# A change to a kernel

A Trainium2 kernel in raw Bass. Each change is traced through the code before it is run; then its result is given, and at the end why.

## The inputs

From the reference program:

~~~python
kernel_name = 'mk_seq_postln_d2_jaxref_r8_89d953'
~~~

The reference program's inputs, by name, type and shape:

~~~text
L0_attn_x: float32 [32, 256, 128]
L0_attn_w_qkv: float32 [384, 128]
L0_attn_w_out: float32 [128, 128]
L0_attn_b_out: float32 [128]
L0_ffn_W_fc: float32 [512, 128]
L0_ffn_ln_w: float32 [512]
L0_ffn_ln_b: float32 [512]
L0_ffn_W_proj: float32 [128, 512]
L1_attn_ln_g: float32 [128]
L1_attn_ln_b: float32 [128]
L1_attn_W_kv: float32 [128, 256]
L1_attn_W_x: float32 [16, 16]
L1_attn_W_xa: float32 [16, 16]
L1_attn_W_out: float32 [128, 128]
L1_ffn_w_gate: int32 [384, 128]
L1_ffn_w_up: int32 [384, 128]
L1_ffn_w_down: int32 [128, 384]
~~~

## The kernel

This version passes the check below. Parts that the changes do not touch are left out, as marked.

~~~python
import numpy as np
import concourse.bass as bass
from concourse import mybir
from contextlib import ExitStack
FP32 = mybir.dt.float32
BF16 = mybir.dt.bfloat16
INT32 = mybir.dt.int32
ALU = mybir.AluOpType
ACT = mybir.ActivationFunctionType
AX = mybir.AxisListType
P = 128
D = 128
TOK = 256
TILES = TOK // P
HEADS = 16
HD = D // HEADS
PAIRS = HEADS // 2
# ... lines 18 to 22 left out
RUNS = ((0, 3), (3, 2), (5, 1))
HEAD_ROWS = SLOTS * HD
PAIR_ROWS = 2 * HEAD_ROWS
# ... lines 26 to 31 stand in the diff
    def plus(self, k):
        n = self.odd + k
        return Batch(self.half + n // 2 if n // 2 else self.half, n % 2)
    def number(self):
        return self.half * 2 + self.odd if self.odd else self.half * 2
def wait(eng, sem, count):
    if isinstance(count, int) and count <= 0:
        return
    eng.wait_ge(sem, count)
def wait_apart(eng, sem, count):
    if not isinstance(count, int):
        count = eng.to_reg(count)
        eng.wait_ge(sem, 1)
    wait(eng, sem, count)
def steps(eng, n, ahead, behind, step):
    def peeled(i):
        step(Batch(i // 2, i % 2), lambda k: 0 <= i + k < n)
    start = max(2, behind + behind % 2)
    end = start + (n - ahead - start) // 2 * 2
    for i in range(-ahead, start):
        peeled(i)
    with eng.Fori(start // 2, end // 2) as half:
        step(Batch(half, 0), lambda k: True)
        step(Batch(half, 1), lambda k: True)
    for i in range(end, n + behind):
        peeled(i)
def times(i, k, n):
    if isinstance(i.half, int):
        return max(0, min(n, 2 * i.half + i.odd + k + 1))
    assert i.odd + k + 1 > -2, "a loop's first step is 2 or later, and no wait is for less than one"
    return i.half * 2 + (i.odd + k + 1)
def rope_tables():
    inv = (1.0 / 10000.0 ** (np.arange(0, HD, 2, dtype=np.float32) / HD)).astype(np.float32)
    angle = np.outer(np.arange(TOK, dtype=np.float32), inv).astype(np.float32)
    table = np.zeros((2, HD, PAIRS, 2, TOK), np.float32)
# ... lines 67 to 70 left out
class Core:
    def __init__(self, nc, ctx, n):
        self.nc, self.ctx, self.n = nc, ctx, n
# ... lines 74 to 79 stand in the diff
        self.w0_qk = sb("w0_qk", [P, 2, 2, D])
        self.w0_v = sb("w0_v", [P, D])
        self.w0_out = sb("w0_out", [P, D])
        self.b0_out = sb("b0_out", [P, D])
# ... lines 84 to 86 left out
        self.cols = sb("cols", [P, 10])
        self.w1_kv = sb("w1_kv", [P, 2, D])
        self.w1_qk = sb("w1_qk", [P, D])
        self.w1_out = sb("w1_out", [P, D])
        self.mix = sb("mix", [P, HEADS, D])
# ... lines 92 to 94 left out
        self.zeros = sb("zeros", [P, TOK])
# ... lines 96 to 98 left out
        self.k_stack = [sb(f"k_stack{k}", [P, PAIRS, TOK], BF16) for k in range(2)]
        self.q_stack = [sb(f"q_stack{k}", [P, 2, PAIRS, TOK], BF16) for k in range(2)]
    def sb(self, name, shape, dt=FP32):
        return self.ctx.enter_context(self.nc.sbuf_tensor(name, shape, dt))
    def sem(self, name):
        return self.ctx.enter_context(self.nc.semaphore(name))
def prepare(nc, core, w):
    bank = core.bank
    with ExitStack() as ctx:
        def sb(name, shape, dt=FP32):
            return ctx.enter_context(nc.sbuf_tensor(name, shape, dt))
        def sem(name):
            return core.sem(name)
# ... lines 112 to 144 left out
        with nc.Block() as block:
            @block.sync
            def _(sp):
                sp.dma_start(raw_qkv[:, :, :], w["w_qkv"].rearrange("(t e) d -> e t d", e=D)).then_inc(load_attn, 16)
                sp.dma_start(raw_out[:, :], w["w_out0"]).then_inc(load_attn, 16)
                sp.dma_start(raw_fc[:, :, :], w["w_fc"].rearrange("(c p) d -> p c d", p=P)).then_inc(load_ffn0, 16)
                sp.dma_start(raw_proj[:, :, :], w["w_proj"].rearrange("p (c d) -> p c d", c=4)).then_inc(load_ffn0, 16)
# ... lines 152 to 157 stand in the diff
                act.dma_start(raw_rows[4:8, :], w["ln_b"].rearrange("(c p) -> c p", p=P)).then_inc(load_rest, 16)
                act.dma_start(raw_rows[8:9, :], w["ln_g1"].rearrange("(a p) -> a p", a=1)).then_inc(load_rest, 16)
# ... lines 160 to 166 left out
            def _(pool):
                pool.memset(core.ident[:, :], 0.0).then_inc(ident_step, 1)
# ... lines 169 to 238 left out
            def _(pe):
# ... lines 240 to 251 left out
                for k in range(2):
                    pe.wait_ge(ternary_ready, k + 1)
                    for c in range(4):
                        last = pe.transpose(bank[2 + k][:, c * D:(c + 1) * D], ternary[:, k, c, :], core.ident[:, :])
                    last.then_inc(ffn0_turned, 1)
                pe.wait_ge(scaled_ready, 1)
                for k in range(3):
                    for c in range(3):
                        last = pe.transpose(bank[4 + k][:, c * D:(c + 1) * D], scaled[:, k, c, :], core.ident[:, :])
                last.then_inc(ffn1_turned, 1)
def attention(nc, core, layer, x_dram, scratch):
    n = core.n
    first = layer == 0
    sides = 2 if first else 1
    scale = float(1.0 / np.sqrt(np.float32(HD))) if first else 1.0
    half_heads = HEADS // 2
# ... lines 268 to 270 left out
    m0, m1 = core.bank[6], core.bank[7]
    groups = HEADS // 4
    with ExitStack() as ctx:
        def sb(name, shape, dt=FP32):
            return ctx.enter_context(nc.sbuf_tensor(f"{name}_{layer}", shape, dt))
# ... lines 276 to 282 stand in the diff
        rest = sb("rest", [P, sides, TOK])
        parts = sb("parts", [P, 3, sides, TOK], BF16)
# ... lines 285 to 297 stand in the diff
            heads_t = [sb(f"heads_t{k}", [P, groups, TOK]) for k in range(2)]
            recips = sb("recips", [P, 2, TILES, half_heads])
            o = sb("o", [P, TILES, D])
        else:
            v_in = sb("v_in", [P, TILES, D])
            values = [sb(f"values{k}", [P, TILES, HEADS, D + 1]) for k in range(2)]
            recips = sb("recips", [P, 2, TILES])
# ... lines 305 to 311 stand in the diff
        qk_taken = sem("qk_taken")
        exact_ready = sem("exact_ready")
        part0_ready = sem("part0_ready")
        rest_ready = sem("rest_ready")
# ... lines 316 to 319 left out
        stacked = [sem(f"stacked{k}") for k in range(2)]
        v_in_psum = sem("v_in_psum")
        v_taken = sem("v_taken")
# ... lines 323 to 326 left out
        shift_rows_ready = sem("shift_rows_ready")
        shifted = [sem(f"shifted{k}") for k in range(2)]
        s_in_psum = sem("s_in_psum")
# ... lines 330 to 332 left out
        heads_in_psum = sem("heads_in_psum")
        recips_ready = sem("recips_ready")
        o_ready = sem("o_ready")
# ... lines 336 to 338 left out
        added_ready = sem("added_ready")
        y_ready = sem("y_ready")
# ... lines 341 to 367 stand in the diff
                        for s, m in RUNS:
                            k = K_PART[s]
                            src = parts[:, k:k + 1, sides - 1, :]
                            if m > 1:
                                src = src.broadcast_to([P, m, TOK])
                            sp.dma_start(scratch[0, s:s + m, :, :].rearrange("s r n -> r s n"), src).then_inc(parts_written, 16)
# ... lines 374 to 407 stand in the diff
                        wait(pool, pv_done, times(i, -1, n) * HEADS)
                        for t in range(TILES):
                            pool.tensor_tensor(values[b.odd][:, t, :, 0:D], core.mix[:, :, :],
                                               v_in[:, t, :].unsqueeze(1).broadcast_to([P, HEADS, D]),
                                               op=ALU.mult).then_inc(values_ready, 1)
                    if on(-1):
                        pool.wait_ge(moments_ready, times(i, -1, n) * TILES)
                        pool.tensor_tensor(shifted_var[:, :], moments[:, :, 1], core.ln_shift[:, 0, :], op=ALU.add).then_inc(var_ready, 1)
                        pool.wait_ge(var_ready, times(i, -1, n))
                        pool.tensor_tensor(rstd[:, :], shifted_var[:, :], core.minus_half[:, 0, :], op=ALU.pow).then_inc(rstd_ready, 1)
                def split(i):
                    zeros = core.zeros[:, :].unsqueeze(1).broadcast_to([P, sides, TOK])
# ... lines 420 to 424 left out
                    pool.tensor_tensor(parts[:, 0, :, :], exact[:, :, :], zeros, op=ALU.add).then_inc(part0_ready, 1)
                    pool.wait_ge(part0_ready, times(i, 2, n))
                    pool.tensor_tensor(rest[:, :, :], exact[:, :, :], parts[:, 0, :, :], op=ALU.subtract).then_inc(rest_ready, 1)
                    pool.wait_ge(rest_ready, times(i, 2, n))
                    pool.tensor_tensor(parts[:, 1, :, :], rest[:, :, :], zeros, op=ALU.add).then_inc(part1_ready, 1)
                    pool.wait_ge(part1_ready, times(i, 2, n))
                    pool.tensor_tensor(parts[:, 2, :, :], rest[:, :, :], parts[:, 1, :, :], op=ALU.subtract).then_inc(parts_ready, 1)
                steps(pool, n, 2, 1, step)
            @block.scalar
            def _(act):
                def shift_rows_out(b, hf):
# ... lines 436 to 465 stand in the diff
                                wait(act, pv_done, times(i, -1, n) * groups)
                                act.activation(values[b.odd][:, :, :, 0:HD],
                                               m1[:, 0:TOK].rearrange("p (t h d) -> p t h d", t=TILES, d=HD),
                                               ACT.Copy).then_inc(v_taken, 1)
# ... lines 470 to 480 stand in the diff
                                wait(act, pv_done, i.number() * groups + (s // 4 - 1))
                            if not first:
# ... lines 483 to 489 stand in the diff
                    dve.wait_ge(recips_ready, b.number() * HEADS + (h + 1))
                    wait(dve, pv_taken, (b.number() * HEADS + h) * TILES)
                    for t in range(TILES):
                        part = pv[h % 2][:, t * (D + 1):t * (D + 1) + D]
                        if h == 0:
                            dve.tensor_scalar(o_sum[b.odd][:, t, :], part, recips[:, h % 2, t:t + 1], None,
                                              ALU.mult).then_inc(pv_taken, 1)
                        else:
                            dve.scalar_tensor_tensor(o_sum[b.odd][:, t, :], part, recips[:, h % 2, t:t + 1],
                                                     o_sum[b.odd][:, t, :], op0=ALU.mult, op1=ALU.add).then_inc(pv_taken, 1)
                def recip_head(b, h):
                    dve.wait_ge(pv_done, b.number() * HEADS + (h + 1))
                    sums = pv[h % 2][:, 0:TILES * (D + 1)].rearrange("p (t c) -> p t c", t=TILES)[:, :, D]
                    dve.reciprocal(recips[:, h % 2, :], sums).then_inc(recips_ready, 1)
                def step(i, on):
                    for s in range(HEADS):
                        lagged, h = (i, s - 3) if s >= 3 else (i.plus(-1), s + HEADS - 3)
                        summing = not first and (on(0) if s >= 3 else on(-1))
                        if summing:
                            recip_head(lagged, h)
                        if on(1):
                            b = i.plus(1)
                            hf, col = s // half_heads, s % 2 * 4 + s // 2 % 4
                            dve.wait_ge(max_in_psum, b.number() * HEADS + (s + 1))
                            dve.tensor_reduce(shifts[:, :, hf, col], s1[s % 2][:, :].rearrange("p (t n) -> p t n", t=TILES),
# ... lines 515 to 563 stand in the diff
                    else:
                        dve.memset(v[:, :, :, D:D + 1], 1.0).then_inc(ones_ready, 1)
                if first:
# ... lines 567 to 573 stand in the diff
                    pe.wait_ge(max_done, b.number() * HEADS + half_heads * (hf + 1))
                    for t in range(TILES):
                        last = pe.transpose(m0[:, :].bitcast(BF16)[0:half_heads, t * P:(t + 1) * P], shifts[:, t, hf, :],
                                            core.ident_bf[:, :])
                    last.then_inc(shifts_in_psum, 1)
                def products_by_group(b, g):
                    if g == 0:
                        pe.wait_ge(v_taken, b.number() + 1)
                    pe.wait_ge(exp_done, b.number() * HEADS + 4 * (g + 1))
                    wait(pe, pv_taken, b.number() * groups + (g - 1))
                    for t in range(TILES):
                        for a in range(4):
                            h = 4 * g + a
                            last = pe.matmul(pv[g % 2][VW * a:VW * (a + 1), 0:TOK], values[b.odd][:, t, h, :],
                                             probs[:, h % RING, t, :], start=(t == 0), stop=(t == TILES - 1),
                                             skip_group_check=True)
                    last.then_inc(pv_done, 1)
                def products_of_head(b, h):
                    if h == 0:
                        pe.wait_ge(values_ready, b.number() * TILES + TILES)
                    pe.wait_ge(exp_done, b.number() * HEADS + (h + 1))
                    wait(pe, pv_taken, (b.number() * HEADS + (h - 1)) * TILES)
                    for q in range(TILES):
                        for t in range(TILES):
                            last = pe.matmul(pv[h % 2][:, q * (D + 1):(q + 1) * (D + 1)], probs[:, h % RING, t, q * P:(q + 1) * P],
                                             values[b.odd][:, t, h, :], start=(t == 0), stop=(t == TILES - 1))
# ... lines 600 to 663 stand in the diff
                            else:
                                pe.wait_ge(pv_taken, times(i, -1, n) * (HEADS * TILES))
                                wait(pe, v_taken, times(i, 1, n))
                                wait(pe, y_ready, times(i, -2, n))
                            for t in range(TILES):
# ... lines 669 to 687 stand in the diff
                                pe.wait_ge(shifted[s // half_heads], b.number() * 32 + 32)
                            wait(pe, exp_done, b.number() * HEADS + (s - 1))
                            for t in range(TILES):
                                last = pe.matmul(s2[s % 2][:, t * TOK:(t + 1) * TOK],
                                                 core.k_stack[b.odd][0:SHIFT_ROW + 1, s // 2, t * P:(t + 1) * P],
                                                 core.q_stack[b.odd][0:SHIFT_ROW + 1, s % 2, s // 2, :], start=True, stop=True)
                            last.then_inc(s_in_psum, 1)
                        if on(1):
                            b = i.plus(1)
                            if s % half_heads == 0:
                                pe.wait_ge(stacked[s // half_heads], b.number() * 64 + 64)
                            wait(pe, max_done, b.number() * HEADS + (s - 1))
                            for t in range(TILES):
                                last = pe.matmul(s1[s % 2][:, t * TOK:(t + 1) * TOK],
                                                 core.q_stack[b.odd][0:PAIR_ROWS, s % 2, s // 2, t * P:(t + 1) * P],
# ... lines 703 to 708 stand in the diff
                            if on(0):
                                products_of_head(i, s - 2)
# ... lines 711 to 717 stand in the diff
    xt_bank, out_bank = core.bank[0], core.bank[5]
    up_banks = (core.bank[1:3], core.bank[6:8])
    turn_banks = core.bank[3:5]
    with ExitStack() as ctx:
        def sb(name, shape, dt=FP32):
            return ctx.enter_context(nc.sbuf_tensor(f"{name}_f0", shape, dt))
        def sem(name):
            return core.sem(f"{name}_f0")
        x_in = [sb(f"x_in{k}", [P, TILES, D]) for k in range(2)]
        x_t = [sb(f"x_t{k}", [P, TOK]) for k in range(2)]
# ... lines 728 to 735 left out
        x_loaded = [sem(f"x_loaded{k}") for k in range(2)]
        xt_in_psum = sem("xt_in_psum")
        xt_ready = sem("xt_ready")
# ... lines 739 to 744 left out
        y_ready = sem("y_ready")
        y_scaled_ready = sem("y_scaled_ready")
        x_ready = sem("x_ready")
# ... lines 748 to 755 left out
                dve.bn_aggr(moments[:, t, :], stats[:, t, :]).then_inc(sems["moments"], 1)
# ... lines 757 to 759 left out
                def step(i, on):
                    if on(4):
                        b = i.plus(4)
                        wait_apart(sp, xt_in_psum, times(i, 2, n))
                        sp.dma_start(x_in[b.odd][:, :, :], core.x_all[:, b.number(), :, :]).then_inc(x_loaded[b.odd], 16)
# ... lines 765 to 767 left out
                def step(i, on):
                    if on(2):
                        pool.wait_ge(h_sems["moments"], times(i, 2, n) * TILES)
                        pool.tensor_tensor(h_var[:, :], h_moments[:, :, 1], core.ln_shift[:, 0, :], op=ALU.add).then_inc(h_sems["var"], 1)
                        pool.wait_ge(h_sems["var"], times(i, 2, n))
                        pool.tensor_tensor(h_rstd[:, :], h_var[:, :], core.minus_half[:, 0, :], op=ALU.pow).then_inc(h_sems["rstd"], 1)
                    if on(0):
                        pool.wait_ge(y_sems["moments"], times(i, 0, n) * TILES)
                        pool.tensor_tensor(y_scaled[:, :, :], y_moments[:, :, 1].unsqueeze(1).broadcast_to([P, 2, TILES]),
                                           core.ln_scale[:, :, :], op=ALU.mult).then_inc(y_scaled_ready, 1)
                        pool.wait_ge(y_scaled_ready, times(i, 0, n))
                        pool.tensor_tensor(y_var[:, :, :], y_scaled[:, :, :], core.ln_shift[:, :, :], op=ALU.add).then_inc(y_sems["var"], 1)
                        pool.wait_ge(y_sems["var"], times(i, 0, n))
                        pool.tensor_tensor(y_rstd[:, :, :], y_var[:, :, :], core.minus_half[:, :, :], op=ALU.pow).then_inc(y_sems["rstd"], 1)
# ... lines 782 to 808 left out
                        dve.wait_ge(h_sems["rstd"], times(i, 1, n))
                        dve.wait_ge(h_sems["moments"], times(i, 1, n) * TILES)
# ... lines 811 to 815 left out
                        dve.wait_ge(y_sems["rstd"], times(i, -1, n))
                        dve.wait_ge(y_sems["moments"], times(i, -1, n) * TILES)
# ... lines 818 to 871 left out
def ffn1(nc, core, out):
# ... lines 873 to 877 left out
    with ExitStack() as ctx:
        def sb(name, shape, dt=FP32):
            return ctx.enter_context(nc.sbuf_tensor(f"{name}_f1", shape, dt))
        def sem(name):
            return core.sem(f"{name}_f1")
        x_in = [sb(f"x_in{k}", [P, TILES, D]) for k in range(2)]
        x_t = [sb(f"x_t{k}", [P, TOK]) for k in range(2)]
# ... lines 885 to 888 left out
        moments = sb("moments", [P, TILES, 2])
        var = sb("var", [P, TILES])
        rstd = sb("rstd", [P, TILES])
        x_out = [sb(f"x_out{k}", [P, TILES, D]) for k in range(2)]
        x_loaded = [sem(f"x_loaded{k}") for k in range(2)]
        xt_in_psum = sem("xt_in_psum")
        xt_ready = sem("xt_ready")
# ... lines 896 to 899 left out
        y_ready = sem("y_ready")
# ... lines 901 to 904 left out
        x_out_ready = sem("x_out_ready")
        stored = [sem(f"stored{k}") for k in range(2)]
        with nc.Block() as block:
            @block.sync
            def _(sp):
                def step(i, on):
                    if on(3):
                        b = i.plus(3)
                        wait_apart(sp, xt_in_psum, times(i, 1, n))
                        sp.dma_start(x_in[b.odd][:, :, :], core.x_all[:, b.number(), :, :]).then_inc(x_loaded[b.odd], 16)
                    if on(-1):
                        b = i.plus(-1)
                        wait_apart(sp, x_out_ready, times(i, -1, n) * TILES)
                        sp.dma_start(out_v[b.number(), :, :, :], x_out[b.odd][:, :, :]).then_inc(stored[b.odd], 16)
# ... lines 919 to 923 left out
                def step(i, on):
                    if on(0):
                        pool.wait_ge(moments_ready, times(i, 0, n) * TILES)
                        pool.tensor_tensor(var[:, :], moments[:, :, 1], core.ln_shift[:, 0, :], op=ALU.add).then_inc(var_ready, 1)
                        pool.wait_ge(var_ready, times(i, 0, n))
                        pool.tensor_tensor(rstd[:, :], var[:, :], core.minus_half[:, 0, :], op=ALU.pow).then_inc(rstd_ready, 1)
# ... lines 930 to 932 left out
                def step(i, on):
                    if on(2):
                        b = i.plus(2)
                        act.wait_ge(xt_in_psum, times(i, 2, n))
                        wait(act, up_in_psum, times(i, 0, n) * chunks)
                        act.activation(x_t[b.odd][:, :], xt_bank[:, 0:TOK], ACT.Copy).then_inc(xt_ready, 1)
                    if on(1):
                        b = i.plus(1)
                        wait(act, h_ready, times(i, 0, n) * chunks)
                        for c in range(chunks):
                            act.wait_ge(up_in_psum, times(i, 0, n) * chunks + (c + 1))
                            act.activation(gate[:, c, :], up_banks[b.odd][c][:, 0:TOK], ACT.Silu).then_inc(gate_ready, 1)
# ... lines 945 to 976 left out
            def _(pe):
                def step(i, on):
                    if on(2):
# ... lines 980 to 982 left out
                        for t in range(TILES):
                            last = pe.transpose(xt_bank[:, t * P:(t + 1) * P], x_in[b.odd][:, t, :], core.ident[:, :])
# ... lines 985 to 993 left out
                    if on(0):
                        pe.wait_ge(h_ready, times(i, 0, n) * chunks)
                        wait(pe, y_ready, times(i, -1, n))
                        for t in range(TILES):
                            for c in range(chunks):
                                last = pe.matmul(out_bank[:, t * P:(t + 1) * P], h_t[i.odd][:, c, t * P:(t + 1) * P],
                                                 core.w1_down[:, c, :], start=(c == 0), stop=(c == chunks - 1))
                        last.then_inc(out_in_psum, 1)
                steps(pe, n, 2, 0, step)
_WEIGHTS = {"w_qkv": "L0_attn_w_qkv", "w_out0": "L0_attn_w_out", "b_out": "L0_attn_b_out", "w_fc": "L0_ffn_W_fc",
            "ln_w": "L0_ffn_ln_w", "ln_b": "L0_ffn_ln_b", "w_proj": "L0_ffn_W_proj", "ln_g1": "L1_attn_ln_g",
            "ln_b1": "L1_attn_ln_b", "w_kv": "L1_attn_W_kv", "w_x": "L1_attn_W_x", "w_out1": "L1_attn_W_out",
            "w_gate": "L1_ffn_w_gate", "w_up": "L1_ffn_w_up", "w_down": "L1_ffn_w_down"}
# ... lines 1007 to 1013 stand in the diff
        prepare(nc, core, w)
        attention(nc, core, 0, x, scratch)
        ffn0(nc, core)
        attention(nc, core, 1, None, scratch)
# ... lines 1018 to 1034 left out
~~~

## The check

Each version is built for the chip and then run in the instruction-level simulator with its race detector on. The run must end, and the outputs must be finite and agree with the reference within bounds. A version can fail by a data race, a semaphore race, a deadlock, NaN or inf, wrong values, a read of memory that it has not written, or a refusal by the build. The simulator fills memory that was never written with NaN and refuses most reads of bytes that still belong to an earlier tile.

## Change 1, to the kernel above

~~~diff
--- before.py
+++ after.py
@@ -26,6 +26,12 @@
 SHIFT_ROW = PAIR_ROWS
 RING = 8
 VW = 32
+SHIFTS1 = 1
+V_SLOT = 2
+HEADS0, HEADS1 = 4, 5
+OT_SLOT, OUT_SLOT, Y_SLOT = 8, 10, 11
+SHIFTS0 = 9
+XT_SLOT, Q_SLOT, K_SLOT = 12, 14, 15
 class Batch:
     def __init__(self, half, odd):
         self.half, self.odd = half, odd
@@ -74,6 +80,8 @@
         sb = self.sb
         self.bank = [ctx.enter_context(nc.psum_tensor(f"bank{k}", [P, BANK], FP32)) for k in range(8)]
         self.x_all = sb("x_all", [P, n, TILES, D])
+        self.x_all_loads = 4
+        self.x_all_loaded = self.sem("x_all_loaded")
         self.xh_all = sb("xh_all", [P, n, TILES, D])
         self.ident = sb("ident", [P, P])
         self.ident_bf = sb("ident_bf", [P, P], BF16)
@@ -152,6 +160,11 @@
                 sp.dma_start(core.rope[:, :, :], w["rope"]).then_inc(load_rest, 16)
                 sp.dma_start(core.w1_kv[:, :, :], w["w_kv"].rearrange("p (t e) -> p t e", t=2)).then_inc(load_rest, 16)
                 sp.dma_start(core.w1_out[:, :], w["w_out1"]).then_inc(load_rest, 16)
+                x = w["x"].rearrange("b (t p) d -> p (b t) d", p=P)
+                to = core.x_all[:, :, :, :].rearrange("p b t d -> p (b t) d")
+                tiles = core.n * TILES // core.x_all_loads
+                for k in range(core.x_all_loads):
+                    sp.dma_start(to[:, k * tiles:(k + 1) * tiles, :], x[:, k * tiles:(k + 1) * tiles, :]).then_inc(core.x_all_loaded, 16)
             @block.scalar
             def _(act):
                 act.dma_start(raw_rows[0:4, :], w["ln_w"].rearrange("(c p) -> c p", p=P)).then_inc(load_rest, 16)
@@ -276,7 +289,6 @@
         def sem(name):
             return core.sem(f"{name}_{layer}")
         x_in = [sb(f"x_in{k}", [P, TILES, D]) for k in range(2)]
-        x_res = [sb(f"x_res{k}", [P, TILES, D]) for k in range(2)]
         x_t = [sb(f"x_t{k}", [P, TOK]) for k in range(2)]
         turned = sb("turned", [P, sides, 2, TOK])
         exact = sb("exact", [P, sides, TOK])
@@ -285,13 +297,12 @@
         shifts = sb("shifts", [P, TILES, 2, half_heads], BF16)
         shift_rows = [sb(f"shift_rows{k}", [half_heads, TOK], BF16) for k in range(2)]
         probs = sb("probs", [P, RING, TILES, TOK])
-        added = [sb(f"added{k}", [P, TILES, D]) for k in range(2)]
+        added = sb("added", [P, TILES, D]) if first else None
         y = sb("y", [P, TILES, D])
         stats = sb("stats", [P, TILES, 6])
         moments = sb("moments", [P, TILES, 2])
         shifted_var = sb("shifted_var", [P, TILES])
         rstd = sb("rstd", [P, TILES])
-        x_out = sb("x_out", [P, TILES, D])
         o_t = sb("o_t", [P, TOK])
         if first:
             values = [sb(f"values{k}", [P, TILES, HEADS, VW]) for k in range(2)]
@@ -305,7 +316,6 @@
             o_sum = [sb(f"o_sum{k}", [P, TILES, D]) for k in range(2)]
         ones_ready = sem("ones_ready")
         x_loaded = [sem(f"x_loaded{k}") for k in range(2)]
-        res_loaded = [sem(f"res_loaded{k}") for k in range(2)]
         xt_in_psum = sem("xt_in_psum")
         xt_ready = sem("xt_ready")
         qk_in_psum = sem("qk_in_psum")
@@ -341,27 +351,38 @@
         stats_ready = sem("stats_ready")
         moments_ready = sem("moments_ready")
         rstd_ready = sem("rstd_ready")
-        x_out_ready = sem("x_out_ready")
-        x_stored = sem("x_stored")
+        x_ready = sem("x_ready")
         def stack_rows(parity):
             return slice(parity * HEAD_ROWS, (parity + 1) * HEAD_ROWS)
         with nc.Block() as block:
             @block.sync
             def _(sp):
                 source = x_dram.rearrange("b (t p) d -> b p t d", p=P) if first else None
-                def step(i, on):
-                    b = i.plus(3)
-                    if on(3):
-                        wait_apart(sp, xt_in_psum, times(i, 1, n))
+                def shift_rows_in(b, hf):
+                    wait_apart(sp, shift_rows_ready, b.number() * 2 + (hf + 1))
+                    for parity in range(2):
+                        sp.dma_start(core.q_stack[b.odd][SHIFT_ROW:SHIFT_ROW + 1, parity, 4 * hf:4 * hf + 4, :].rearrange("q r n -> q (r n)"),
+                                     shift_rows[hf][4 * parity:4 * parity + 4, :]).then_inc(shifted[hf], 16)
+                def stack_in(b, i, on, hf):
+                    if on(0):
+                        wait_apart(sp, s_in_psum, i.number() * HEADS + half_heads * (hf + 1))
+                    prs = slice(4 * hf, 4 * hf + 4)
+                    for parity in range(2):
+                        for side, to in ((0, core.k_stack[b.odd][stack_rows(parity), prs, :]),
+                                         (1, core.q_stack[b.odd][stack_rows(parity), parity, prs, :])):
+                            src = scratch[side, :, parity * 64:(parity + 1) * 64, :].rearrange(
+                                "s (d r) n -> s d r n", r=PAIRS)[:, :, prs, :].rearrange("s d r n -> s d (r n)")
+                            sp.dma_start(to.rearrange("q r n -> q (r n)"), src).then_inc(stacked[hf], 16)
+                def step(i, on):
+                    if on(4):
+                        b = i.plus(4)
+                        wait_apart(sp, xt_in_psum, times(i, 2, n))
                         src = source[b.number(), :, :, :] if first else core.xh_all[:, b.number(), :, :]
                         sp.dma_start(x_in[b.odd][:, :, :], src).then_inc(x_loaded[b.odd], 16)
-                    b = i
                     if on(0):
-                        wait_apart(sp, added_ready, times(i, -2, n))
-                        src = source[b.number(), :, :, :] if first else core.x_all[:, b.number(), :, :]
-                        sp.dma_start(x_res[b.odd][:, :, :], src).then_inc(res_loaded[b.odd], 16)
-                    b = i.plus(2)
+                        shift_rows_in(i, 1)
                     if on(2):
+                        b = i.plus(2)
                         wait_apart(sp, parts_ready, times(i, 2, n))
                         wait_apart(sp, stacked[0], times(i, 1, n) * 64)
                         wait_apart(sp, stacked[1], times(i, 1, n) * 64)
@@ -374,34 +395,24 @@
                             sp.dma_start(scratch[1, s:s + m, :, :].rearrange("s r n -> r s n"),
                                          parts[:, Q_PART[s]:Q_PART[s] + m, 0, :]).then_inc(parts_written, 16)
                         wait_apart(sp, parts_written, times(i, 2, n) * (32 * len(RUNS)))
-                        for hf in range(2):
-                            if on(0):
-                                wait_apart(sp, s_in_psum, i.number() * HEADS + half_heads * (hf + 1))
-                            prs = slice(4 * hf, 4 * hf + 4)
-                            for parity in range(2):
-                                for side, to in ((0, core.k_stack[b.odd][stack_rows(parity), prs, :]),
-                                                 (1, core.q_stack[b.odd][stack_rows(parity), parity, prs, :])):
-                                    src = scratch[side, :, parity * 64:(parity + 1) * 64, :].rearrange(
-                                        "s (d r) n -> s d r n", r=PAIRS)[:, :, prs, :].rearrange("s d r n -> s d (r n)")
-                                    sp.dma_start(to.rearrange("q r n -> q (r n)"), src).then_inc(stacked[hf], 16)
-                    b = i.plus(-1)
-                    if on(-1):
-                        wait_apart(sp, x_out_ready, times(i, -1, n) * TILES)
-                        sp.dma_start(core.x_all[:, b.number(), :, :], x_out[:, :, :]).then_inc(x_stored, 16)
-                steps(sp, n, 3, 1, step)
-                sp.wait_ge(x_stored, 16 * n)
+                        stack_in(b, i, on, 0)
+                    if on(1):
+                        shift_rows_in(i.plus(1), 0)
+                    if on(2):
+                        stack_in(i.plus(2), i, on, 1)
+                steps(sp, n, 4, 0, step)
             @block.gpsimd
             def _(pool):
                 def step(i, on):
-                    b = i.plus(-1)
-                    if on(-1):
-                        pool.wait_ge(res_loaded[b.odd], (b.half + 1) * 16)
-                        wait(pool, y_ready, times(i, -2, n))
-                        bias = core.b0_out[:, :] if first else core.zeros[:, 0:D]
-                        pool.tensor_tensor(added[b.odd][:, :, :], x_res[b.odd][:, :, :],
-                                           bias.unsqueeze(1).broadcast_to([P, TILES, D]), op=ALU.add).then_inc(added_ready, 1)
                     if on(2):
                         split(i)
+                    if first and on(-1):
+                        b = i.plus(-1)
+                        pool.wait_ge(core.x_all_loaded, 16 * core.x_all_loads)
+                        wait(pool, y_ready, times(i, -2, n))
+                        pool.tensor_tensor(added[:, :, :], core.x_all[:, b.number(), :, :],
+                                           core.b0_out[:, :].unsqueeze(1).broadcast_to([P, TILES, D]),
+                                           op=ALU.add).then_inc(added_ready, 1)
                     if not first and on(1):
                         b = i.plus(1)
                         pool.wait_ge(v_taken, times(i, 1, n))
@@ -436,30 +447,16 @@
                     act.wait_ge(shifts_in_psum, b.number() * 2 + (hf + 1))
                     wait(act, shifted[hf], b.number() * 32)
                     act.activation(shift_rows[hf][:, :], m0[:, :].bitcast(BF16)[0:half_heads, 0:TOK], ACT.Copy).then_inc(shift_rows_ready, 1)
-                    act.wait_ge(shift_rows_ready, b.number() * 2 + (hf + 1))
-                    for parity in range(2):
-                        act.dma_start(core.q_stack[b.odd][SHIFT_ROW:SHIFT_ROW + 1, parity, 4 * hf:4 * hf + 4, :].rearrange("q r n -> q (r n)"),
-                                      shift_rows[hf][4 * parity:4 * parity + 4, :]).then_inc(shifted[hf], 16)
                 def take_heads(b, g):
                     act.wait_ge(pv_done, b.number() * groups + (g + 1))
                     act.activation(heads_t[b.odd][:, g, :], pv[g % 2][:, 0:TOK], ACT.Copy).then_inc(pv_taken, 1)
                 def step(i, on):
                     for s in range(HEADS):
-                        if s == 0 and on(2):
-                            b = i.plus(2)
-                            act.wait_ge(xt_in_psum, times(i, 2, n))
-                            if first:
-                                act.activation(x_t[b.odd][:, :], m1[:, 0:TOK], ACT.Copy).then_inc(xt_ready, 1)
-                            else:
-                                act.activation(x_t[b.odd][:, :], m1[:, 0:TOK], ACT.Identity, scale=core.cols[:, 8:9],
-                                               bias=core.cols[:, 9:10]).then_inc(xt_ready, 1)
-                        if s == 2 and on(0):
+                        if s == SHIFTS1 and on(0):
                             shift_rows_out(i, 1)
                         if s == 2 and first and on(-1):
                             take_heads(i.plus(-1), 3)
-                        if s in (6, 10, 14) and first and on(0):
-                            take_heads(i, (s - 6) // 4)
-                        if s == 5 and on(1):
+                        if s == V_SLOT + 1 and on(1):
                             b = i.plus(1)
                             act.wait_ge(v_in_psum, times(i, 1, n))
                             if first:
@@ -470,11 +467,21 @@
                             else:
                                 wait(act, values_ready, times(i, 0, n) * TILES)
                                 act.activation(v_in[:, :, :].rearrange("p t d -> p (t d)"), m1[:, 0:TOK], ACT.Copy).then_inc(v_taken, 1)
-                        if s == (10 if first else 7) and on(-1):
+                        if s in (6, 10, 14) and first and on(0):
+                            take_heads(i, (s - 6) // 4)
+                        if s == OT_SLOT and on(-1):
                             act.wait_ge(ot_in_psum, times(i, -1, n))
                             act.activation(o_t[:, :], m1[:, 0:TOK], ACT.Copy).then_inc(ot_ready, 1)
-                        if s == 11 and on(1):
+                        if s == SHIFTS0 and on(1):
                             shift_rows_out(i.plus(1), 0)
+                        if s == XT_SLOT and on(3):
+                            b = i.plus(3)
+                            act.wait_ge(xt_in_psum, times(i, 3, n))
+                            if first:
+                                act.activation(x_t[b.odd][:, :], m1[:, 0:TOK], ACT.Copy).then_inc(xt_ready, 1)
+                            else:
+                                act.activation(x_t[b.odd][:, :], m1[:, 0:TOK], ACT.Identity, scale=core.cols[:, 8:9],
+                                               bias=core.cols[:, 9:10]).then_inc(xt_ready, 1)
                         if on(0):
                             act.wait_ge(s_in_psum, i.number() * HEADS + (s + 1))
                             if first and s % 4 == 0:
@@ -483,7 +490,7 @@
                                 wait(act, pv_done, i.number() * HEADS + (s + 1 - RING))
                             act.activation(probs[:, s % RING, :, :].rearrange("p t n -> p (t n)"), s2[s % 2][:, :], ACT.Exp,
                                            scale=scale).then_inc(exp_done, 1)
-                steps(act, n, 2, 1, step)
+                steps(act, n, 3, 1, step)
             @block.vector
             def _(dve):
                 def sum_head(b, h):
@@ -515,49 +522,53 @@
                                               op=ALU.max, axis=AX.X, negate=True).then_inc(max_done, 1)
                         if summing:
                             sum_head(lagged, h)
-                        if first and s in (2, 3) and on(2):
-                            side = s - 2
-                            dve.wait_ge(qk_in_psum, times(i, 1, n) * 2 + (side + 1))
-                            wait(dve, exact_ready, times(i, 1, n))
+                        if first and s in (Q_SLOT, K_SLOT) and on(3):
+                            side = int(s == K_SLOT)
+                            dve.wait_ge(qk_in_psum, times(i, 2, n) * 2 + (side + 1))
+                            wait(dve, exact_ready, times(i, 2, n))
                             dve.tensor_tensor(turned[:, side, :, :], (m1, m0)[side][:, :].rearrange("p (v n) -> p v n", v=2),
                                               core.rope[:, :, :], op=ALU.mult).then_inc(qk_taken, 1)
-                        if not first and s == 2 and on(2):
-                            dve.wait_ge(qk_in_psum, times(i, 2, n))
-                            wait(dve, rest_ready, times(i, 1, n))
+                        if not first and s == Q_SLOT and on(3):
+                            dve.wait_ge(qk_in_psum, times(i, 3, n))
+                            wait(dve, rest_ready, times(i, 2, n))
                             dve.tensor_copy(exact[:, 0, :], m1[:, 0:TOK]).then_inc(qk_taken, 1)
-                        if first and s == 7 and on(-1):
-                            for k, m in enumerate((m0, m1)):
-                                heads = m[:, :].rearrange("p (t h c) -> p t h c", t=TILES, c=VW)
+                        if first and on(-1) and s in (HEADS0, HEADS0 + 1, HEADS1, HEADS1 + 1):
+                            k = int(s >= HEADS1)
+                            heads = (m0, m1)[k][:, :].rearrange("p (t h c) -> p t h c", t=TILES, c=VW)
+                            if s == (HEADS0, HEADS1)[k]:
                                 dve.wait_ge(heads_in_psum, times(i, -2, n) * 2 + (k + 1))
                                 dve.reciprocal(recips[:, k, :, :], heads[:, :, :, HD]).then_inc(recips_ready, 1)
-                            for k, m in enumerate((m0, m1)):
-                                heads = m[:, :].rearrange("p (t h c) -> p t h c", t=TILES, c=VW)
+                            else:
                                 dve.wait_ge(recips_ready, times(i, -2, n) * 2 + (k + 1))
                                 dve.tensor_tensor(o[:, :, k * 64:(k + 1) * 64].rearrange("p t (h d) -> p t h d", d=HD),
                                                   heads[:, :, :, 0:HD],
                                                   recips[:, k, :, :].unsqueeze(3).broadcast_to([P, TILES, half_heads, HD]),
                                                   op=ALU.mult).then_inc(o_ready, 1)
-                        if s == (13 if first else 10) and on(-1):
+                        if s == Y_SLOT and on(-1):
                             b = i.plus(-1)
-                            wait(dve, x_out_ready, times(i, -2, n) * TILES)
+                            wait(dve, x_ready, times(i, -2, n) * TILES)
+                            if first:
+                                dve.wait_ge(added_ready, times(i, -1, n))
                             dve.wait_ge(out_in_psum, times(i, -1, n))
-                            dve.wait_ge(added_ready, times(i, -1, n))
-                            dve.tensor_tensor(y[:, :, :].rearrange("p t d -> p (t d)"), m1[:, 0:TOK],
-                                              added[b.odd][:, :, :].rearrange("p t d -> p (t d)"), op=ALU.add).then_inc(y_ready, 1)
+                            dve.tensor_tensor(y[:, :, :], m1[:, 0:TOK].rearrange("p (t d) -> p t d", t=TILES),
+                                              added[:, :, :] if first else core.x_all[:, b.number(), :, :],
+                                              op=ALU.add).then_inc(y_ready, 1)
+                        if s == Y_SLOT + 1 and on(-1):
                             wait_apart(dve, y_ready, times(i, -1, n))
                             for t in range(TILES):
                                 dve.bn_stats(stats[:, t, :], y[:, t, :]).then_inc(stats_ready, 1)
+                        if s == Y_SLOT + 2 and on(-1):
                             wait_apart(dve, var_ready, times(i, -2, n))
                             wait_apart(dve, stats_ready, times(i, -1, n) * TILES)
                             for t in range(TILES):
                                 dve.bn_aggr(moments[:, t, :], stats[:, t, :]).then_inc(moments_ready, 1)
                     if on(-1):
+                        b = i.plus(-1)
                         dve.wait_ge(rstd_ready, times(i, -1, n))
                         dve.wait_ge(moments_ready, times(i, -1, n) * TILES)
-                        wait(dve, x_stored, times(i, -2, n) * 16)
-                        for t in range(TILES):
-                            dve.tensor_scalar(x_out[:, t, :], y[:, t, :], moments[:, t, 0:1], rstd[:, t:t + 1],
-                                              ALU.subtract, ALU.mult).then_inc(x_out_ready, 1)
+                        for t in range(TILES):
+                            dve.tensor_scalar(core.x_all[:, b.number(), t, :], y[:, t, :], moments[:, t, 0:1], rstd[:, t:t + 1],
+                                              ALU.subtract, ALU.mult).then_inc(x_ready, 1)
                 for v in values:
                     if first:
                         dve.memset(v[:, :, :, HD:VW], 0.0).then_inc(ones_ready, 1)
@@ -567,7 +578,7 @@
                     for k, v in enumerate(values):
                         dve.wait_ge(ones_ready, k + 1)
                         dve.memset(v[:, :, :, HD:HD + 1], 1.0).then_inc(ones_ready, 1)
-                steps(dve, n, 2, 1, step)
+                steps(dve, n, 3, 1, step)
             @block.tensor
             def _(pe):
                 def shifts_turned(b, hf):
@@ -600,64 +611,35 @@
                     last.then_inc(pv_done, 1)
                 def step(i, on):
                     for s in range(HEADS):
-                        if s == 0 and on(2):
-                            b = i.plus(2)
-                            pe.wait_ge(x_loaded[b.odd], (b.half + 1) * 16)
-                            wait(pe, y_ready, times(i, -2, n))
-                            wait(pe, qk_taken, times(i, 1, n) * sides)
-                            wait(pe, v_taken, times(i, 0, n))
-                            for t in range(TILES):
-                                last = pe.transpose(m1[:, t * P:(t + 1) * P], x_in[b.odd][:, t, :], core.ident[:, :])
-                            last.then_inc(xt_in_psum, 1)
-                        if s == 1 and on(-1):
+                        if s == SHIFTS1 and on(0):
+                            pe.wait_ge(shift_rows_ready, i.number() * 2 + 1)
                             if first:
-                                products_by_group(i.plus(-1), 3)
-                        if s == 1 and on(0):
-                            pe.wait_ge(shift_rows_ready, i.number() * 2 + 1)
+                                wait(pe, qk_taken, times(i, 2, n) * 2)
                             shifts_turned(i, 1)
-                        if s == 1 and on(2):
-                            b = i.plus(2)
-                            pe.wait_ge(xt_ready, times(i, 2, n))
-                            if first:
-                                for v in range(2):
-                                    last = pe.matmul(m1[:, v * TOK:(v + 1) * TOK], core.w0_qk[:, 0, v, :], x_t[b.odd][:, :],
-                                                     start=True, stop=True)
-                            else:
-                                last = pe.matmul(m1[:, 0:TOK], core.w1_qk[:, :], x_t[b.odd][:, :], start=True, stop=True)
-                            last.then_inc(qk_in_psum, 1)
-                        if first and s == 2 and on(2):
-                            b = i.plus(2)
-                            wait(pe, shift_rows_ready, times(i, 0, n) * 2)
-                            wait(pe, qk_taken, times(i, 1, n) * 2)
-                            for v in range(2):
-                                last = pe.matmul(m0[:, v * TOK:(v + 1) * TOK], core.w0_qk[:, 1, v, :], x_t[b.odd][:, :],
-                                                 start=True, stop=True)
-                            last.then_inc(qk_in_psum, 1)
-                        if s == 4 and on(1):
+                        if s == V_SLOT and on(1):
                             b = i.plus(1)
-                            wait(pe, qk_taken, times(i, 2, n) * sides - (sides - 1) if on(2) else times(i, 2, n) * sides)
+                            wait(pe, qk_taken, times(i, 2, n) * sides - (sides - 1))
                             wait(pe, y_ready, times(i, -2, n))
                             w_v = core.w0_v[:, :] if first else core.w1_kv[:, 1, :]
                             for t in range(TILES):
                                 last = pe.matmul(m1[:, t * P:(t + 1) * P], x_t[b.odd][:, t * P:(t + 1) * P], w_v,
                                                  start=True, stop=True)
                             last.then_inc(v_in_psum, 1)
-                        if first and s == 6 and on(-1):
+                        if first and s in (HEADS0, HEADS1) and on(-1):
                             b = i.plus(-1)
+                            k = int(s == HEADS1)
                             pe.wait_ge(pv_taken, times(i, -1, n) * groups)
-                            for k, m in enumerate((m0, m1)):
-                                if k == 0:
-                                    wait(pe, qk_taken, times(i, 2, n) * 2)
-                                    wait(pe, shift_rows_ready, times(i, 0, n) * 2)
-                                else:
-                                    wait(pe, v_taken, times(i, 1, n))
-                                    wait(pe, y_ready, times(i, -2, n))
-                                for t in range(TILES):
-                                    for g in range(2):
-                                        last = pe.transpose(m[:, (2 * t + g) * P:(2 * t + g + 1) * P],
-                                                            heads_t[b.odd][:, 2 * k + g, t * P:(t + 1) * P], core.ident[:, :])
-                                last.then_inc(heads_in_psum, 1)
-                        if s == (9 if first else 6) and on(-1):
+                            if k == 0:
+                                wait(pe, shift_rows_ready, times(i, 0, n) * 2)
+                            else:
+                                wait(pe, v_taken, times(i, 1, n))
+                                wait(pe, y_ready, times(i, -2, n))
+                            for t in range(TILES):
+                                for g in range(2):
+                                    last = pe.transpose((m0, m1)[k][:, (2 * t + g) * P:(2 * t + g + 1) * P],
+                                                        heads_t[b.odd][:, 2 * k + g, t * P:(t + 1) * P], core.ident[:, :])
+                            last.then_inc(heads_in_psum, 1)
+                        if s == OT_SLOT and on(-1):
                             b = i.plus(-1)
                             if first:
                                 pe.wait_ge(o_ready, times(i, -1, n) * 2)
@@ -669,19 +651,44 @@
                                 src = o[:, t, :] if first else o_sum[b.odd][:, t, :]
                                 last = pe.transpose(m1[:, t * P:(t + 1) * P], src, core.ident[:, :])
                             last.then_inc(ot_in_psum, 1)
-                        if s == 10 and on(1):
+                        if s == SHIFTS0 and on(1):
                             if first:
-                                wait(pe, o_ready, times(i, -1, n) * 2)
+                                wait(pe, o_ready, times(i, -1, n) * 2 - 1)
                                 wait(pe, qk_taken, times(i, 2, n) * 2)
                             wait(pe, shift_rows_ready, times(i, 0, n) * 2)
                             shifts_turned(i.plus(1), 0)
-                        if s == (12 if first else 9) and on(-1):
+                        if s == OUT_SLOT and on(-1):
                             pe.wait_ge(ot_ready, times(i, -1, n))
                             w_out = core.w0_out if first else core.w1_out
                             for t in range(TILES):
                                 last = pe.matmul(m1[:, t * P:(t + 1) * P], o_t[:, t * P:(t + 1) * P], w_out[:, :],
                                                  start=True, stop=True)
                             last.then_inc(out_in_psum, 1)
+                        if s == XT_SLOT and on(3):
+                            b = i.plus(3)
+                            pe.wait_ge(x_loaded[b.odd], (b.half + 1) * 16)
+                            wait(pe, y_ready, times(i, -1, n))
+                            wait(pe, qk_taken, times(i, 2, n) * sides)
+                            wait(pe, v_taken, times(i, 1, n))
+                            for t in range(TILES):
+                                last = pe.transpose(m1[:, t * P:(t + 1) * P], x_in[b.odd][:, t, :], core.ident[:, :])
+                            last.then_inc(xt_in_psum, 1)
+                        if s in (Q_SLOT, K_SLOT)[:sides] and on(3):
+                            b = i.plus(3)
+                            side = int(s == K_SLOT)
+                            if side == 0:
+                                pe.wait_ge(xt_ready, times(i, 3, n))
+                            else:
+                                if on(1):
+                                    pe.wait_ge(shift_rows_ready, i.plus(1).number() * 2 + 1)
+                                wait(pe, qk_taken, times(i, 2, n) * 2)
+                            if first:
+                                for v in range(2):
+                                    last = pe.matmul((m1, m0)[side][:, v * TOK:(v + 1) * TOK], core.w0_qk[:, side, v, :],
+                                                     x_t[b.odd][:, :], start=True, stop=True)
+                            else:
+                                last = pe.matmul(m1[:, 0:TOK], core.w1_qk[:, :], x_t[b.odd][:, :], start=True, stop=True)
+                            last.then_inc(qk_in_psum, 1)
                         if on(0):
                             b = i
                             if s % half_heads == 0:
@@ -703,6 +710,8 @@
                                                  core.k_stack[b.odd][0:PAIR_ROWS, s // 2, :], start=True, stop=True)
                             last.then_inc(max_in_psum, 1)
                         if first:
+                            if s == 1 and on(-1):
+                                products_by_group(i.plus(-1), 3)
                             if s in (5, 9, 13) and on(0):
                                 products_by_group(i, (s - 5) // 4)
                         elif s >= 2:
@@ -711,7 +720,7 @@
                         elif on(-1):
                             products_of_head(i.plus(-1), s + HEADS - 2)
                 pe.wait_ge(ones_ready, 4 if first else 2)
-                steps(pe, n, 2, 1, step)
+                steps(pe, n, 3, 1, step)
 def ffn0(nc, core):
     n = core.n
     chunks = 4
@@ -1007,7 +1016,7 @@
 def build(nc, x, weights, out):
     n = x.shape[0]
     scratch = nc.dram_tensor("score_parts", (2, SLOTS, P, TOK), BF16, kind="Internal").ap()
-    w = dict(weights)
+    w = dict(weights, x=x)
     w["rope"] = nc.inline_tensor(rope_tables(), name="rope_tables").ap()
     with ExitStack() as ctx:
         core = Core(nc, ctx, n)
~~~

### Trace

1. Hunks in diff order.
   - Slot constants: SHIFTS1=1, V_SLOT=2, HEADS0, HEADS1 = 4, 5, OT_SLOT=8, SHIFTS0=9, OUT_SLOT=10, Y_SLOT=11, XT/Q/K = 12/14/15.
   - `Core`: `x_all_loads`, `x_all_loaded`. `prepare`: four DMAs fill `x_all` from `w["x"]`.
   - `attention` buffers: `x_res`, `x_out` and the second `added` go, with `res_loaded`, `x_out_ready`, `x_stored`. `x_ready` is added.
   - SP: loads four ahead, issues the shift-row DMAs, splits the stack DMAs.
   - Pool: `split` comes first, and `added` is made from `x_all` in layer 0 only.
   - ACT: no DMAs, x_t taken three ahead.
   - DVE: Q/K taken three ahead, head normalisation spread over slots, y/stats/aggr spread, output into `x_all`.
   - PE: the same slots, waits re-derived for banks m0 (6) and m1 (7).
   - `build`: `w` gains `x`.

2. x_all load. `"b (t p) d -> p (b t) d"` merges strides 256·128 and 128·128 over t=2, which is one uniform step. Is the load ordered before its readers? Pool waits `core.x_all_loaded, 16 * core.x_all_loads` = 64, the full count of four DMAs. DVE then waits `added_ready` before it overwrites that batch. Closed.

3. x_in reuse. Step i loads batch i+4 into the slot of i+2, and `wait_apart(sp, xt_in_psum, times(i, 2, n))` asks for i+3 transposes, batch i+2 included. PE did that one at step i-1, slot 12. Safe, and no cycle.

4. x_t reuse. ACT writes batch i+3 at slot 12 over batch i+1. The last reader is the V matmul of i+1 at slot 2, and ACT waited `v_in_psum` for it at slot 3. The order holds.

5. Shift rows on SP. `shift_rows_in(i+1, 0)` waits `shift_rows_ready` of 2(i+1)+1, from ACT slot 9 of step i. ACT overwrites `shift_rows[hf]` only after `shifted[hf]` reaches 32b. The old q_stack row's readers (batch i-1) ended before ACT passed `s_in_psum` for batch i. At i=-1, SP does the parts of batch 1, `stack_in(1,·,0)`, `shift_rows_in(0,0)`, `stack_in(1,·,1)`. PE needs only the stacks of batch 0, issued at i=-2. No cycle appears there.

6. Banks in prologue steps, layer 0. V into m1 at slot 2 waits `times(i,2,n)*2 - 1`, the Q half of batch i+2 taken. XT at slot 12 waits v_taken, qk_taken and y_ready. K into m0 waits the shift rows of i+1 and qk_taken of i+2, and `shifts_turned(i,1)` waits both of those halves. Steps -3 to 0 run: with `on(-1)` false, no head normalisation is reached, and at step 0 slot 9 the o_ready count is -1, which `wait` skips.

7. Step 1 of layer 0 is the first with `on(-1)`, for batch 0. PE slot 4 transposes heads into m0 (heads_in_psum 1), and slot 5 into m1 (2). Which DVE slots consume them? The condition is `s in (HEADS0, HEADS0 + 1, HEADS1, HEADS1 + 1)` = (4, 5, 5, 6), so 5 stands for two jobs. By hand:
   - s=4: `k = int(s >= HEADS1)` = 0, and `s == (HEADS0, HEADS1)[k]` is 4==4. The reciprocal for k=0 is issued; recips_ready becomes 1.
   - s=5: k=1, and 5==5. The reciprocal for k=1 is issued; recips_ready becomes 2.
   - s=6: k=1, and 6==5 is false. The multiply for k=1 waits recips_ready ≥ 2 and writes `o[:, :, 64:128]`; o_ready becomes 1.

   Is there any slot where k=0 takes the else branch? It would need s<5 and s≠4 within (4,5,6), and none exists. So the k=0 multiply is never emitted, and `o[:, :, 0:64]` is never written.

8. Who waits on that? PE at slot 8: `pe.wait_ge(o_ready, times(i, -1, n) * 2)`. At i=1 this is 2, while o_ready stands at 1. The next increment is the k=1 multiply in DVE's step 2. Can DVE reach it? In step 1, DVE slot 11 has `dve.wait_ge(out_in_psum, times(i, -1, n))` = 1. That increment comes from PE slot 10, behind PE's blocked slot 8. DVE may stop even earlier, since `max_in_psum` for heads of batch 2 past slot 7 also comes from PE. Neither engine can move, and no other printed line increments o_ready.

9. Could that wait be skipped or met otherwise? `on(-1)` is true at i=1 for any n ≥ 1, and step 1 is peeled because `start` is 2, so the count is the plain integer 2. The stall comes on every schedule.

10. Could something else fail earlier? `added` and y: the operands are [P,2,128] throughout with one PSUM input, legal for VectorE. Pool's added operands are all SBUF. `times(i,-1,n)*2 - 1` in the loop is at least 3. Added space is nil, since several buffers are removed. The unwritten half of `o` would be read by the OT transpose, but that is exactly the instruction held behind the unmet wait. The left-out lines 420 to 424 hold waits of `split` that cannot be checked here; nothing printed suggests a race before step 1.

11. Weighing. The unwritten half of `o` sits behind a wait that cannot be met, so NaN or an unwritten read is not reached. The certain first failure is PE stuck at o_ready ≥ 2 in layer 0, step 1, with DVE stuck behind PE. The forecast is a hang caused by HEADS0 + 1 being equal to HEADS1.

Verdict before the run: it deadlocks (chance of passing: 2 in 100).

### Result

The version deadlocked.

~~~text
DeadlockException: Deadlock detected!
simulate(): machine quiescent with 16 timeline(s) still parked — deadlock:
  Core 0: PE waits for DVE, DVE waits for PE.
  The program has branches, so an instruction said to be still to come may never run.
  Core 0: PE is stuck at I-2214 (Matmult, kernel.py:652): o_ready_0 (Sem150) is 1 and must be >= 2. DVE I-1458 (TensorTensor, kernel.py:543) would add 1, b
~~~

## Trying a fix

Steps 7 and 8 found it: o_ready_0 (Sem150) is 1 because DVE never emits the k=0 multiply, while PE I-2214 needs 2. DVE I-1458, a later multiply, lies behind PE; the message is cut there. HEADS1 must exceed HEADS0 + 1 and finish before OT_SLOT, so 6.

~~~diff
--- before.py
+++ after.py
@@ -29,5 +29,5 @@
 SHIFTS1 = 1
 V_SLOT = 2
-HEADS0, HEADS1 = 4, 5
+HEADS0, HEADS1 = 4, 6
 OT_SLOT, OUT_SLOT, Y_SLOT = 8, 10, 11
 SHIFTS0 = 9
~~~

DVE now has slots 4, 5, 6 and 7 for two reciprocals and two multiplies, so o_ready reaches 2 before OT_SLOT 8. PE fills m1 at slot 6, after v_taken from ACT slot 3, and SHIFTS0 at 9 still finds the first half consumed. No buffer grows. The remaining risk is a fault hidden behind step 1, in the longer lookahead or the left-out waits of split; the printed waits traced show none. Chance of passing: 86 in 100.

The patched version passed the check.

The run confirms that `HEADS0, HEADS1 = 4, 6` cures the fault under the check; the patched version was not run on a chip. PE's transposes for k = 1, their reciprocal and their multiply come one slot later, and the rest of the change stays. The "HEADS1 must exceed HEADS0 + 1" above holds only for the shared if/else: two separate tests in the DVE block, one for each half, would let slot 5 do both jobs.

## Why change 1 failed

The rule comes from the code's own counts: a wait for 2 increments per batch needs both increments emitted ahead of it, and an if/else on the slot number emits one job per slot. Before the change both loops over m0 and m1 ran in full at `s == 7`, so no job depended on a slot of its own. A chip (not run) would hang too, since the Trainium skill's page on debugging hangs names unsatisfiable semaphore waits as a cause.

The trace in hindsight. Step 7 decided it by walking the slots, step 8 by matching the count against the wait, and step 9 by showing that step 1 is peeled. Step 8's "DVE may stop even earlier" also recounts correctly: with a batch 2 present, DVE's slot 8 needs a max_in_psum increment that PE issues after its blocked wait. Step 10 left the waits of `split` open, because those lines are left out. The patched version ran to its end with them unchanged, and met no failure in the orderings closed in steps 2 to 6 either.

To carry over. When a block is spread over named slots with if/else on the slot number, list the slots with their real values and count the emitted increments against the waits. Adjacent constants can make one slot stand for two jobs, and an exclusive branch then drops one.
